# A change to a kernel

A Trainium2 kernel in Tile. Each change is traced through the code before it is run; then its result is given, and at the end why.

## The inputs

From the reference program:

~~~python
kernel_name = 'mk_adj_resnorm_d4_adj_256_0c1270'
~~~

The reference program's inputs, by name, type and shape:

~~~text
x: float32 [128, 128, 256]
adj: float32 [128, 128]
L0_gnn_W_lin: float32 [256, 256]
L0_gnn_W_val: float32 [256, 256]
L0_gnn_a: float32 [4, 64]
L0_gnn_W_out: float32 [256, 256]
L0_gnn_src: int32 [512]
L0_gnn_dst: int32 [512]
L1_gnn_W1: float32 [256, 512]
L1_gnn_W2: float32 [512, 1024]
L1_gnn_W3: float32 [1024, 256]
L2_gnn_W: float32 [3, 256, 256]
L2_gnn_bias: float32 [256]
L3_gnn_W1: float32 [512, 256]
L3_gnn_b1: float32 [512]
L3_gnn_g1: float32 [512]
L3_gnn_be1: float32 [512]
L3_gnn_W2: float32 [256, 512]
L3_gnn_b2: float32 [256]
L3_gnn_g2: float32 [256]
L3_gnn_be2: float32 [256]
~~~

## The kernel

This version passes the check below. Parts that the changes do not touch are left out, as marked.

~~~python
from contextlib import ExitStack
import concourse.bass as bass
import concourse.tile as tile
from concourse import mybir
from concourse.masks import make_identity
from concourse._compat import with_exitstack
F32 = mybir.dt.float32
I32 = mybir.dt.int32
AF = mybir.ActivationFunctionType
ALU = mybir.AluOpType
AX = mybir.AxisListType
PSUM = bass.MemoryType.PSUM
DRAM = bass.MemoryType.DRAM
SLOPE = 0.2
LOG_EPS = 1e-8
EPS = 1e-5
BIG = 1e38
DROP = -1e30
@with_exitstack
def gnn_stack(ctx: ExitStack, tc: tile.TileContext, x, adj, w_qv_t, a, w_out_t, src, dst,
              w1, w2, w3, l2_w, l2_bias, l3_w1_t, l3_b1, l3_g1, l3_be1, l3_w2_t, l3_b2, l3_g2, l3_be2, out):
    nc = tc.nc
    B, N, D = x.shape
    H, DH = a.shape
    E = src.shape[0]
    P = 128
    assert N == P and D == 2 * P and E == 4 * P and H * DH == D and DH == 64
    NE = E // P
    DC = D // P
    QB = 4
    NQ = B // QB
    R = QB * H
# ... lines 33 to 35 left out
    K3 = F3 // P
    const = ctx.enter_context(tc.tile_pool(name="const", bufs=1))
    dram = ctx.enter_context(tc.tile_pool(name="dram", bufs=1, space=DRAM))
    psum = ctx.enter_context(tc.tile_pool(name="psum", bufs=8, space=PSUM))
    def ctile(shape, name, dtype=F32, pool=const):
        return pool.tile(shape, dtype, tag=name, name=name)
    def ps(name):
        return psum.tile([P, 512], F32, tag="ps", name=name)
    x3_dram = [ctile([P, QB * D], f"x3d{q}", pool=dram) for q in range(NQ)]
    z_dram = [ctile([P, K3 * QB * N], f"zd{q}", pool=dram) for q in range(NQ)]
# ... lines 46 to 55 left out
    w2t = ctile([P, K3, D], "l3w2")
    sc1, sh1 = ctile([P, K3], "sc1"), ctile([P, K3], "sh1")
    sc2, sh2 = ctile([P, DC], "sc2"), ctile([P, DC], "sh2")
    bn_t = ctile([P, 8, 4], "bn_t")
    zpool = ctx.enter_context(tc.tile_pool(name="zpool", bufs=1))
    kept = {}
    def batch_norm(stats, c, vecs, scale, shift, slot):
        b, gamma, beta = (vecs[:, i, c:c + 1] for i in range(3))
        t = bn_t[:, slot]
        nc.vector.bn_aggr(t[:, 0:2], stats[:, c].rearrange("p q s -> p (q s)"))
        nc.scalar.activation(t[:, 2:3], t[:, 1:2], AF.Sqrt, bias=eps)
        nc.vector.tensor_scalar(t[:, 3:4], t[:, 0:1], b, b, op0=ALU.add, op1=ALU.subtract)
        nc.vector.reciprocal(t[:, 2:3], t[:, 2:3])
        nc.vector.tensor_mul(scale[:, c:c + 1], gamma, t[:, 2:3])
        nc.vector.scalar_tensor_tensor(shift[:, c:c + 1], t[:, 3:4], scale[:, c:c + 1], beta,
                                       op0=ALU.mult, op1=ALU.subtract, reverse1=True)
    def norm_stats(pool, r):
        n = r.shape[1]
        st = pool.tile([P, n, 6], F32, tag="ln_st", name="ln_st", bufs=3)
        mv = pool.tile([P, n, 2], F32, tag="ln_mv", name="ln_mv", bufs=3)
        for i in range(n):
            nc.vector.bn_stats(st[:, i, :], r[:, i, :])
        for i in range(n):
            nc.vector.bn_aggr(mv[:, i, :], st[:, i, :])
        return mv
    def norm_root(pool, mv):
        sd = pool.tile([P, mv.shape[1]], F32, tag="ln_sd", name="ln_sd", bufs=3)
        nc.scalar.activation(sd, mv[:, :, 1], AF.Sqrt, bias=eps)
        return sd
    def norm_apply(pool, r, mv, sd):
        n = r.shape[1]
        rs = pool.tile([P, n], F32, tag="ln_rs", name="ln_rs", bufs=3)
        nc.vector.reciprocal(rs, sd)
        for i in range(n):
            nc.vector.tensor_scalar(r[:, i, :], r[:, i, :], mv[:, i, 0:1], rs[:, i:i + 1],
                                    op0=ALU.subtract, op1=ALU.mult)
    def layer_norm(pool, r):
        mv = norm_stats(pool, r)
        norm_apply(pool, r, mv, norm_root(pool, mv))
    with ExitStack() as phase:
        cst = phase.enter_context(tc.tile_pool(name="cst", bufs=1))
        class Quad:
            pass
        quads = [Quad() for _ in range(NQ)]
        def cload(shape, name, ap, eng=None, dtype=F32, pool=cst):
            t = ctile(shape, name, dtype, pool)
            (eng or nc.sync).dma_start(t, ap)
            return t
        ws = phase.enter_context(tc.tile_pool(name="ws", bufs=2))
        wk = phase.enter_context(tc.tile_pool(name="wk", bufs=2))
        def load_x(q, tag="xr", bufs=3, pool=wk):
            t = pool.tile([P, QB, D], F32, tag=tag, name=f"{tag}{q}", bufs=bufs)
            nc.sync.dma_start(t, x[q * QB:(q + 1) * QB].rearrange("b n d -> n b d"))
            return t
        quads[0].xr = load_x(0)
# ... lines 111 to 125 left out
        def temp(name):
            return wk.tile([P, 512], F32, tag="t", name=name, bufs=6)
        def values_in(k, xg, copy=None):
            copy = copy or nc.vector.tensor_copy
            s = quads[k]
            s.xts = []
            for j in range(0, QB, 2):
                pt = ps("pt").rearrange("p (b c n) -> p b c n", b=2, c=DC)
                for t in range(2):
                    for c in range(DC):
                        nc.tensor.transpose(pt[:, t, c, :], xg[:, j + t, c * P:(c + 1) * P], ident)
                xt = temp("xt").rearrange("p (b c n) -> p b c n", b=2, c=DC)
                copy(xt, pt)
                s.xts.append(xt)
        def values(k, i, copy=None, queue=None):
            copy = copy or nc.vector.tensor_copy
            s = quads[k]
            if i == 0:
                s.qt = wk.tile([P, QB, D], F32, tag="xb", name=f"qt{k}", bufs=1)
                s.xv = ws.tile([P, QB, D], F32, tag="xv", name=f"xv{k}", bufs=3)
            pq = ps("pq")
            for c in range(DC):
                nc.tensor.matmul(pq, s.xts[i // 2][:, i % 2, c, :], wqv[:, c, :], start=(c == 0), stop=(c == DC - 1))
            nc.scalar.copy(s.qt[:, i, :], pq[:, :D])
            copy(s.xv[:, i, :], pq[:, D:])
            if i == QB - 1:
                s.qd = q_dram[k % 4]
                (queue or nc.sync).dma_start(s.qd, s.qt.rearrange("p b d -> p (b d)"))
        def gather(k, z=None):
            s = quads[k]
            s.z = z or [ws.tile([P, QB * D], F32, tag="zs", name=f"zs{k}_{c}", bufs=NE) for c in range(NE)]
            jobs = [(t, c) for t in range(2) for c in range(NE)]
            if k == 0:
                jobs = [(0, 0), (0, 1), (1, 0), (0, 2), (1, 1), (0, 3), (1, 2), (1, 3)]
            for t, c in jobs:
                idx, op = ((src_idx, ALU.bypass), (dst_idx, ALU.add))[t]
                nc.gpsimd.indirect_dma_start(out=s.z[c], out_offset=None, in_=s.qd,
                                             in_offset=bass.IndirectOffsetOnAxis(ap=idx[:, c:c + 1], axis=0),
                                             compute_op=op)
        def score(k, c):
            s = quads[k]
            if c == 0:
                s.es = ws.tile([P, NE, R], F32, tag="es", name=f"es{k}", bufs=1)
            z = s.z[c]
            nc.vector.scalar_tensor_tensor(z, z, SLOPE, z, op0=ALU.mult, op1=ALU.max)
            z3 = z.rearrange("p (b d) -> p b d", d=D)
            nc.vector.tensor_mul(z3, z3, a_bc.unsqueeze(1).to_broadcast([P, QB, D]))
            nc.vector.reduce_sum(s.es[:, c, :], z.rearrange("p (r d) -> p r d", d=DH), axis=AX.X)
            if c == NE - 1:
                nc.vector.tensor_add(s.es, s.es, log_col.unsqueeze(2).to_broadcast([P, NE, R]))
        def softmax_parts(k):
            s = quads[k]
            pe = ps("pe")
            for c in range(NE):
                nc.tensor.transpose(pe[:R, c * P:(c + 1) * P], s.es[:, c, :], ident)
            f = wk.tile([R, E], F32, tag="f", name="f", bufs=1)
            nc.vector.tensor_tensor_scan(f, reset_f, pe[:R, :], initial=0.0, op0=ALU.add, op1=ALU.max)
            yield
            m = wk.tile([R, E], F32, tag="m", name="m", bufs=1)
            nc.vector.tensor_tensor_scan(m[:, ::-1], reset_b[:, ::-1], f[:, ::-1], initial=0.0,
                                         op0=ALU.add, op1=ALU.max)
            yield
            e = wk.tile([R, E], F32, tag="e", name="e", bufs=1)
            nc.vector.tensor_sub(e, pe[:R, :], m)
            nc.scalar.activation(e, e, AF.Exp)
            yield
            nc.vector.tensor_tensor_scan(f, keep_f, e, initial=0.0, op0=ALU.mult, op1=ALU.add)
            yield
            nc.vector.tensor_tensor_scan(m[:, ::-1], keep_b[:, ::-1], f[:, ::-1], initial=0.0,
                                         op0=ALU.mult, op1=ALU.max)
            s.ex, s.den = e, m
        def attention(k):
            s = quads[k]
            pa = ps("pat")[:, :2 * NE * R].rearrange("p (s c r) -> p s c r", s=2, c=NE)
            for i, t in ((0, s.ex), (1, s.den)):
                for c in range(NE):
                    nc.tensor.transpose(pa[:, i, c, :], t[:, c * P:(c + 1) * P], ident[:R, :R])
            rden = wk.tile([P, NE, R], F32, tag="rden", name="rden", bufs=1)
            nc.vector.reciprocal(rden, pa[:, 1])
            s.at = wk.tile([P, NE, R], F32, tag="at", name="at", bufs=1)
            nc.vector.tensor_mul(s.at, rden, pa[:, 0])
        def scatter(k):
            s = quads[k]
            ad = att_dram[k % 2]
            for c in range(NE):
                nc.gpsimd.indirect_dma_start(out=ad, out_offset=bass.IndirectOffsetOnAxis(ap=att_idx[:, c:c + 1], axis=0),
                                             in_=s.at[:, c, :], in_offset=None)
            s.ad = wk.tile([P, N * R], F32, tag="ad", name=f"ad{k}", bufs=1)
            nc.sync.dma_start(s.ad, ad[:N * N, :].rearrange("(t s) r -> t (s r)", s=N))
        def by_row(k, j, copy=None):
            s = quads[k]
            if j == 0:
                s.adc = wk.tile([P, R, N], F32, tag="adc", name=f"adc{k}", bufs=1)
            (copy or nc.scalar.copy)(s.adc[:, j * H:(j + 1) * H, :],
                                     s.ad.rearrange("p (s r) -> p r s", r=R)[:, j * H:(j + 1) * H, :])
        def stage_a(k):
            s = quads[k]
            yts = []
            for j in range(0, QB, 2):
                py = ps("py").rearrange("p (b c n) -> p b c n", b=2, c=DC)
                for t in range(2):
                    for dc in range(DC):
                        for h in range(2):
                            r0 = (j + t) * H + dc * 2 + h
                            d0 = dc * P + h * DH
                            nc.tensor.matmul(py[h * DH:(h + 1) * DH, t, dc, :], s.xv[:, j + t, d0:d0 + DH], s.adc[:, r0, :],
                                             start=True, stop=True, tile_position=(0, h * DH))
                yt = temp("yt").rearrange("p (b c n) -> p b c n", b=2, c=DC)
                (nc.vector.tensor_copy if j else nc.scalar.copy)(yt, py)
                yts.append(yt)
            for j in range(0, QB, 2):
                po = ps("po").rearrange("p (b d) -> p b d", d=D)
                for t in range(2):
                    for dc in range(DC):
                        nc.tensor.matmul(po[:, t, :], yts[j // 2][:, t, dc, :], wo[:, dc, :],
                                         start=(dc == 0), stop=(dc == DC - 1))
                xj = s.xr[:, j:j + 2, :]
                nc.vector.tensor_add(xj, xj, po)
                layer_norm(wk, xj)
        def mix1(k, j):
            s = quads[k]
            pm = ps("pm").rearrange("p (b c n) -> p b c n", b=2, c=DC)
            for t in range(2):
                for dc in range(DC):
                    nc.tensor.matmul(pm[:, t, dc, :], s.xr[:, j + t, dc * P:(dc + 1) * P], wt_t,
                                     start=True, stop=True)
            mx = temp("mx").rearrange("p (b c n) -> p b c n", b=2, c=DC)
            nc.scalar.copy(mx, pm)
            if j == 0:
                s.mx = {}
                s.h1 = {}
                s.m2 = m2_tile()
            s.mx[j] = mx
        def first(k, i):
            s = quads[k]
            ph = ps("ph")
            for dc in range(DC):
                nc.tensor.matmul(ph, s.mx[i // 2 * 2][:, i % 2, dc, :], w1_sb[:, dc, :],
                                 start=(dc == 0), stop=(dc == DC - 1))
            h1 = temp("h1")
            nc.scalar.activation(h1, ph, AF.Relu)
            s.h1[i] = h1
        B11, B21, B22, T1, T2, T3, T4 = range(7)
        def m2_tile():
            return wk.tile([P, 7, 2, 2, N], F32, tag="m2", name="m2", bufs=1)
        def mix2(k, i):
            s = quads[k]
            pm = ps("pm2").rearrange("p (r c n) -> p r c n", r=2, n=N)
            for c in range(K1):
                nc.tensor.matmul(pm[:, c // 2, c % 2, :], s.h1[i][:, c * P:(c + 1) * P], wt_t, start=True, stop=True)
            m2 = [s.m2[:, t, :, i % 2, :] for t in range(7)]
            if i < 2:
                nc.vector.tensor_copy(s.m2[:, B11:B21 + 1, :, i, :], pm)
                return
            nc.scalar.copy(m2[B22], pm[:, 1])
            nc.vector.tensor_sub(m2[T1], pm[:, 0], m2[B11])
            nc.vector.tensor_sub(m2[T3], m2[B22], pm[:, 0])
            nc.vector.tensor_sub(m2[T2], m2[B22], m2[T1])
            nc.vector.tensor_sub(m2[T4], m2[B21], m2[T2])
        def second_sums():
            a11, a12 = w2_sb[:, :2, :512], w2_sb[:, 2:, :512]
            a21, a22 = w2_sb[:, :2, 512:], w2_sb[:, 2:, 512:]
            s1, s2, s4 = (w2_s[:, i] for i in range(3))
            nc.gpsimd.tensor_add(s1, a21, a22)
            nc.gpsimd.tensor_sub(s2, s1, a11)
            nc.gpsimd.tensor_sub(a21, a11, a21)
            nc.gpsimd.tensor_sub(s4, a12, s2)
            second.blocks = {"A11": a11, "A12": a12, "A22": a22, "S1": s1, "S2": s2, "S3": a21, "S4": s4}
        def second(k, between):
            s = quads[k]
            s.h2 = [wk.tile([P, 2, QB, N], F32, tag="h2", name=f"h2_{g}", bufs=4) for g in range(4)]
            y, z, x = [None] * 2, [None] * 2, [None] * 2
            p1, u2, u3 = [None] * 2, [None] * 2, [None] * 2
            def product(bank, g, blk_a, blk_b):
                new = bank[g] is None
                if new:
                    bank[g] = ps("ph2").rearrange("p (i b n) -> p i b n", i=2, b=2)
                wa = second.blocks[blk_a]
                for i in range(2):
                    f = (2 * g + i) * P
                    for c in range(2):
                        nc.tensor.matmul(bank[g][:, i].rearrange("p b n -> p (b n)"), wa[:, c, f:f + P],
                                         s.m2[:, blk_b, c].rearrange("p b n -> p (b n)"),
                                         start=new and i == 0 and c == 0, stop=i == 1 and c == 1,
                                         skip_group_check=True)
            def keep(to, g, name):
                to[g] = temp(name).rearrange("p (i b n) -> p i b n", i=2, b=2)
                nc.scalar.copy(to[g], y[g])
            def block(g, row, col):
                return s.h2[2 * row + g][:, :, 2 * col:2 * col + 2, :]
            def total(g, row, col, bank, kept_):
                nc.vector.tensor_add(block(g, row, col), bank[g], kept_[g])
            def relu(g, row, col, src_=None):
                h = block(g, row, col)
                nc.scalar.activation(h, h if src_ is None else src_, AF.Relu)
            def after(i):
                for f in between.get(i, ()):
                    f()
            product(y, 0, "A11", B11)
            keep(p1, 0, "p1")
            after(0)
            product(z, 0, "S1", T1)
            after(1)
            product(y, 1, "A11", B11)
            keep(p1, 1, "p1")
            after(2)
            product(y, 0, "S2", T2)
            keep(u2, 0, "u2")
            after(3)
            product(x, 0, "A12", B21)
            total(0, 0, 0, x, p1)
            after(4)
            product(y, 1, "S2", T2)
            keep(u2, 1, "u2")
            relu(0, 0, 0)
            after(5)
            product(y, 0, "S3", T3)
            keep(u3, 0, "u3")
            total(0, 1, 1, z, u3)
            after(6)
            product(z, 1, "S1", T1)
            relu(0, 1, 1)
            after(7)
            product(y, 1, "S3", T3)
            keep(u3, 1, "u3")
            total(1, 1, 1, z, u3)
            after(8)
            product(y, 0, "A22", T4)
            relu(0, 1, 0, y[0])
            relu(1, 1, 1)
            after(9)
            product(z, 0, "S4", B22)
            total(0, 0, 1, z, u2)
            after(10)
            product(y, 1, "A22", T4)
            relu(1, 1, 0, y[1])
            relu(0, 0, 1)
            after(11)
            product(x, 1, "A12", B21)
            total(1, 0, 0, x, p1)
            after(12)
            product(z, 1, "S4", B22)
            total(1, 0, 1, z, u2)
            relu(1, 0, 0)
            relu(1, 0, 1)
            after(13)
        def third(k, j, between=None):
            s = quads[k]
            p3 = ps("p3")
            for t in range(2):
                if t and between:
                    between()
                for f in range(K2):
                    nc.tensor.matmul(p3[:, t * D:(t + 1) * D], s.h2[f // 2][:, f % 2, j + t, :], w3_sb[:, f, :],
                                     start=(f == 0), stop=(f == K2 - 1))
            s3 = temp("s3")
            nc.scalar.copy(s3, p3)
            if j == 0:
                s.s3 = {}
            s.s3[j] = s3
        def third_mix(k, j):
            s = quads[k]
            po = ps("po1")
            nc.tensor.matmul(po, wt_t, s.s3[j], start=True, stop=True)
            xj = s.xr[:, j:j + 2, :]
            nc.vector.tensor_add(xj, xj, po.rearrange("p (b d) -> p b d", d=D))
            s.mv = norm_stats(wk, xj)
        def third_norm(k, j):
            s = quads[k]
            xj = s.xr[:, j:j + 2, :]
            norm_apply(wk, xj, s.mv, norm_root(wk, s.mv))
            if j == 0:
                s.xb = wk.tile([P, QB, D], F32, tag="xb", name=f"xb{k}", bufs=1)
            nc.gpsimd.tensor_add(s.xb[:, j:j + 2, :], xj, bias.unsqueeze(1).to_broadcast([P, 2, D]))
        def stage_e(k):
            s = quads[k]
            mss, po, pt = {}, None, None
            def mix(i):
                nonlocal pt
                ms = wk.tile([P, 3 * DC * N], F32, tag="ms", name="ms").rearrange("p (k c n) -> p k c n", k=3, c=DC)
                pm = ps("pm3").rearrange("p (c k n) -> p c k n", c=DC, k=2)
                for dc in range(DC):
                    nc.tensor.matmul(pm[:, dc].rearrange("p k n -> p (k n)"), s.xr[:, i, dc * P:(dc + 1) * P],
                                     split_t.rearrange("p k n -> p (k n)"), start=True, stop=True)
                nc.scalar.copy(ms[:, 1:3].rearrange("p k c n -> p c k n"), pm)
                pt = ps("pt3")[:, :DC * N].rearrange("p (c n) -> p c n", c=DC)
                for dc in range(DC):
                    nc.tensor.transpose(pt[:, dc, :], s.xr[:, i, dc * P:(dc + 1) * P], ident)
                nc.vector.tensor_mul(ms[:, 0], pt, diag_bc.unsqueeze(1).to_broadcast([P, DC, N]))
                mss[i] = ms
            def prod(i):
                nonlocal po
                if i % 2 == 0:
                    po = ps("po2").rearrange("p (b d) -> p b d", d=D)
                for n3, (t, dc) in enumerate((t, dc) for t in range(3) for dc in range(DC)):
                    nc.tensor.matmul(po[:, i % 2, :], mss[i][:, t, dc, :], l2w[:, t, dc, :],
                                     start=(n3 == 0), stop=(n3 == 3 * DC - 1))
                if i % 2:
                    xj = s.xr[:, i - 1:i + 1, :]
                    nc.vector.tensor_add(xj, s.xb[:, i - 1:i + 1, :], po)
            mix(0)
            mix(1)
            prod(0)
            mix(2)
            prod(1)
            mix(3)
            layer_norm(wk, s.xr[:, 0:2, :])
            prod(2)
            prod(3)
            layer_norm(wk, s.xr[:, 2:4, :])
            nc.sync.dma_start(x3_dram[k], s.xr.rearrange("p b d -> p (b d)"))
        def stage_f(k):
            s = quads[k]
            ag = [wk.tile([P, 3 * DC * N], F32, tag="ms", name="ag")[:, :QB * N] for _ in range(DC)]
            pas = [ps("pa") for _ in range(DC)]
            for i0, dc in ((i0, dc) for i0 in range(0, QB, 2) for dc in range(DC)):
                for i in (i0, i0 + 1):
                    nc.tensor.matmul(pas[dc][:, i * N:(i + 1) * N], s.xr[:, i, dc * P:(dc + 1) * P], ahat_t,
                                     start=True, stop=True)
            for dc, pa in enumerate(pas):
                if dc == 0:
                    nc.scalar.copy(ag[dc], pa)
                else:
                    nc.vector.tensor_copy(ag[dc], pa)
            s.ag = ag
        def hidden(k, c):
            s = quads[k]
            if c == 0:
                s.zt = zpool.tile([P, K3, QB * N], F32, tag="z", name="z", bufs=1)
            ph = ps("ph3")
            for dc in range(DC):
                nc.tensor.matmul(ph, l3w1[:, dc, c * P:(c + 1) * P], s.ag[dc],
                                 start=(dc == 0), stop=(dc == DC - 1))
            if k < NQ - 1:
                nc.scalar.copy(s.zt[:, c, :], ph)
            nc.vector.bn_stats(st1[:, c, k, :], ph)
            if k == NQ - 1:
                kept["z"] = s.zt
                batch_norm(st1, c, bn1, sc1, sh1, c)
                nc.scalar.activation(s.zt[:, c, :], ph, AF.Relu, bias=sh1[:, c:c + 1], scale=sc1[:, c:c + 1])
            elif c == K3 - 1:
                nc.sync.dma_start(z_dram[k], s.zt.rearrange("p c n -> p (c n)"))
        cst2 = phase.enter_context(tc.tile_pool(name="cst2", bufs=1))
# ... lines 469 to 473 left out
        l2w = ctile([P, 3, DC, D], "l2w", pool=cst2)
        bias = ctile([P, D], "bias", pool=cst2)
        l3w1 = ctile([P, DC, F3], "l3w1", pool=cst2)
        halves_left = []
        def scratch(name, dtype=F32):
            if not halves_left:
                t = wk.tile([P, 2, E], F32, tag="h2", name=name, bufs=4)
                halves_left.extend((t[:, 1], t[:, 0]))
            t = halves_left.pop()
            return t if dtype == F32 else t.bitcast(dtype)
        def iteration(k):
            a, c, b, e, g = k - 1, k, k + 1, k + 2, k + 3
            has_a, has_c, has_b, has_e, has_g = a >= 0, c < NQ, b < NQ, e < NQ, g < NQ
            first_one = k == 0
            if has_b and b > 2:
                quads[b].xr = load_x(b)
            if has_a:
                stage_e(a)
            if has_c:
                between = {i: [] for i in range(14)}
                if first_one:
                    between[1] += [lambda: attention(b), lambda: scatter(b)]
                if has_e:
                    for c_, i in enumerate((0, 5, 9, 13)):
                        between[i].append(lambda c_=c_: score(e, c_))
                if has_b:
                    for j, i in enumerate((3, 6, 10, 13)):
                        between[i].append(lambda j=j: by_row(b, j))
                second(c, between)
            if has_g and not first_one:
                values_in(g, quads[g].xg)
                if g + 1 < NQ:
                    quads[g + 1].xg = load_x(g + 1, "xg", 1, ws)
            if has_a:
                stage_f(a)
            steps = softmax_parts(e) if has_e else iter(())
            for i in range(QB):
                if has_g and not first_one:
                    values(g, i)
                if i in (1, 3):
                    next(steps, None)
            for i in range(K3):
                if has_a:
                    hidden(a, i)
                next(steps, None)
            if has_g:
                gather(g)
            if has_b:
                stage_a(b)
            if has_e:
                attention(e)
                scatter(e)
            if has_c:
                third(c, 0)
                if has_b:
                    third(c, 2)
                    third_mix(c, 0)
                    mix1(b, 0)
                    third_norm(c, 0)
                else:
                    third(c, 2, lambda: third_mix(c, 0))
                    third_norm(c, 0)
                third_mix(c, 2)
            if has_b:
                mix1(b, 2)
                first(b, 0)
            if has_c:
                third_norm(c, 2)
            if has_b:
                for i in range(QB):
                    if i + 1 < QB:
                        first(b, i + 1)
                    mix2(b, i)
        def start():
            cols_i = wk.tile([P, 2, NE], I32, tag="cols_i", name="cols_i", bufs=1)
            rows_i = [scratch(f"row_i{t}", I32) for t in range(2)]
# ... lines 550 to 554 left out
            pos = scratch("pos")
            nc.gpsimd.iota(pos, pattern=[[1, E]], base=0, channel_multiplier=0,
                           allow_small_or_imprecise_dtypes=True)
            small = [wk.tile([P, NE], F32, tag=f"small{i}", name=f"small{i}", bufs=1) for i in range(8)]
            pos_col, key_col, rank, pair_col, count, again, picked, weight = small
            nc.gpsimd.iota(pos_col, pattern=[[P, NE]], base=0, channel_multiplier=1,
                           allow_small_or_imprecise_dtypes=True)
            zero = m2_tile().rearrange("p t c b n -> p (t c b n)")[:, :N * R]
            nc.gpsimd.memset(zero, 0.0)
            nc.vector.memset(keep_f, 0.0)
            nc.vector.memset(keep_b, 0.0)
            ends = wk.tile([P, 4, NE], F32, tag="ends", name="ends", bufs=1)
            nc.vector.tensor_copy(ends[:, :2, :], cols_i)
            nc.vector.scalar_tensor_tensor(key_col, ends[:, 0, :], float(E), pos_col, op0=ALU.mult, op1=ALU.add)
            adj_idx = wk.tile([P, NE], I32, tag="adj_idx", name="adj_idx", bufs=1)
# ... lines 570 to 579 left out
            src_wide = wk.tile([P, NE, R], F32, tag="src_wide", name="src_wide", bufs=1)
# ... lines 581 to 592 left out
            def sorted_columns(t):
                pc = ps("pcol")[:, :NE * 2].rearrange("p (c t) -> p c t", t=2)
                for c in range(NE):
                    for i in range(NE):
                        nc.tensor.matmul(pc[:, c, :], perm[:, i, c * P:(c + 1) * P], ends[:, t:t + 2, i],
                                         start=(i == 0), stop=(i == NE - 1))
                return pc
# ... lines 600 to 611 left out
            z2 = zpool.tile([P, 2, QB * D], F32, tag="z", name="z_1", bufs=1)
# ... lines 613 to 674 left out
            pr = ps("diag_ps")[:, :N]
            nc.tensor.matmul(pr, ones, diag, start=True, stop=True)
            nc.vector.tensor_copy(diag_bc, pr)
            nc.vector.tensor_add(an, a_sb, ident)
            sums = wk.tile([P, 6], F32, tag="sums", name="sums", bufs=1)
            nc.vector.tensor_mul(diag, an, ident)
            nc.vector.reduce_sum(sums[:, 0:1], an, axis=AX.X)
            nc.vector.reduce_sum(sums[:, 1:2], diag, axis=AX.X)
            pr = ps("col_ps")[:, :1]
            nc.tensor.matmul(pr, an, ones[:, 0:1], start=True, stop=True)
            nc.vector.tensor_add(sums[:, 2:3], sums[:, 0:1], pr)
            nc.vector.tensor_sub(sums[:, 3:4], sums[:, 2:3], sums[:, 1:2])
            nc.scalar.activation(sums[:, 4:5], sums[:, 3:4], AF.Sqrt)
            dinv = sums[:, 5:6]
            nc.vector.reciprocal(dinv, sums[:, 4:5])
            nc.vector.tensor_scalar(diag, an, dinv, None, op0=ALU.mult)
            pr = ps("half_ps")[:, :N]
            nc.tensor.transpose(pr, diag, ident)
            nc.vector.tensor_scalar(ahat_t, pr, dinv, None, op0=ALU.mult)
            gather(2)
            second_sums()
            for c in range(NE - 1):
                score(1, c)
            for j in range(QB):
                by_row(0, j, nc.vector.tensor_copy if j % 2 else None)
            stage_a(0)
            values_in(3, xg3, nc.scalar.copy)
            quads[4].xg = load_x(4, "xg", 1, ws)
            for i in range(QB):
                values(3, i)
            score(1, NE - 1)
            nc.sync.dma_start(l3w1, l3_w1_t.rearrange("(c p) f -> p c f", p=P))
            nc.sync.dma_start(w2t, l3_w2_t.rearrange("(c p) f -> p c f", p=P))
            mix1(0, 0)
            mix1(0, 2)
            steps = softmax_parts(1)
            first(0, 0)
            next(steps)
            for i in range(QB):
                if i + 1 < QB:
                    first(0, i + 1)
                mix2(0, i)
                next(steps, None)
        with tc.manual_schedule(engines=None):
            start()
            for k in range(NQ + 1):
                iteration(k)
    with ExitStack() as phase:
        bufs = phase.enter_context(tc.tile_pool(name="bufs", bufs=1))
        cst = phase.enter_context(tc.tile_pool(name="cst3", bufs=1))
        keep = phase.enter_context(tc.tile_pool(name="keep", bufs=1))
        wk = phase.enter_context(tc.tile_pool(name="wk3", bufs=2))
        st2 = ctile([P, DC, NQ, 6], "st2", pool=cst)
        NB = 14
        def buf(name):
            return bufs.tile([P, 2 * QB * N], F32, tag="buf", name=name, bufs=NB)
        def load_z(q):
            if q == NQ - 1:
                return [kept["z"][:, 2 * h:2 * h + 2, :] for h in range(2)]
            z = [buf(f"zl{q}_{h}").rearrange("p (c n) -> p c n", c=2) for h in range(2)]
            zq = z_dram[q].rearrange("p (c n) -> p c n", c=K3)
            for h in range(2):
                nc.sync.dma_start(z[h], zq[:, 2 * h:2 * h + 2, :])
            return z
        order = [NQ - 1] + list(range(NQ - 1))
        outs = {}
        diag2 = ctile([P, DC, P], "diag2", pool=cst)
        shift_bc = ctile([P, D], "shift_bc", pool=cst)
        wide = ctile([P, DC, P], "wide", pool=cst)
        def halves(q, o, ag):
            nc.scalar.activation(ag[:, o, :2 * N], ag[:, o, :2 * N], AF.Identity, bias=sh2[:, o:o + 1],
                                 scale=sc2[:, o:o + 1])
        def spread(o):
            nc.vector.tensor_scalar(wide[:, o, :], ident, sh2[:, o:o + 1], None, op0=ALU.mult)
            nc.vector.tensor_scalar(diag2[:, o, :], ident, sc2[:, o:o + 1], None, op0=ALU.mult)
        with tc.manual_schedule(engines=None):
            for q in order:
                z = load_z(q)
                if q < NQ - 1:
                    for c in range(K3):
                        zc = z[c // 2][:, c % 2, :]
                        nc.scalar.activation(zc, zc, AF.Relu, bias=sh1[:, c:c + 1], scale=sc1[:, c:c + 1])
                ag = keep.tile([P, DC, QB * N], F32, tag=f"agg{q}", name=f"agg{q}", bufs=1)
                po = [ps("po3") for _ in range(DC)]
                jobs = [(o, c) for o in range(DC) for c in range(K3)]
                if q == NQ - 1:
                    jobs = [(o, c) for c in range(K3) for o in range(DC)]
                for o, c in jobs:
                    nc.tensor.matmul(po[o], w2t[:, c, o * P:(o + 1) * P], z[c // 2][:, c % 2, :],
                                     start=(c == 0), stop=(c == K3 - 1))
                for o in range(DC):
                    nc.vector.bn_stats(st2[:, o, q, :], po[o])
                    if q == order[-1]:
                        batch_norm(st2, o, bn2, sc2, sh2, K3 + o)
                        halves(0, o, outs[0])
                        spread(o)
                    nc.vector.tensor_copy(ag[:, o, :], po[o])
                outs[q] = ag
            x3s, sums, mvs, coefs = {}, {}, {}, {}
            def load_x3(q):
                x3s[q] = buf(f"x3l{q}").rearrange("p (b d) -> p b d", b=QB)
                nc.sync.dma_start(x3s[q], x3_dram[q].rearrange("p (b d) -> p b d", b=QB))
            def scaled(q):
                ag = outs[q]
                pt = [ps("pt3").rearrange("p (b d) -> p b d", d=D) for _ in range(2)]
                for o in range(DC):
                    if q > 0:
                        halves(q, o, ag)
                    for j in range(2):
                        nc.tensor.transpose(pt[0][:, j, o * P:(o + 1) * P], ag[:, o, j * N:(j + 1) * N], ident)
                if q == 0:
                    pr = ps("shift_ps")[:, :D]
                    nc.tensor.matmul(pr, ones, wide.rearrange("p o n -> p (o n)"), start=True, stop=True)
                    nc.scalar.copy(shift_bc, pr)
                nc.gpsimd.tensor_add(x3s[q][:, 2:, :], x3s[q][:, 2:, :], shift_bc.unsqueeze(1).to_broadcast([P, 2, D]))
                for j in range(2):
                    for o in range(DC):
                        nc.tensor.matmul(pt[1][:, j, o * P:(o + 1) * P], ag[:, o, (j + 2) * N:(j + 3) * N], diag2[:, o, :],
                                         start=(j == 0 and o == 0), stop=False, skip_group_check=True)
                nc.tensor.matmul(pt[1], ident, x3s[q][:, 2:, :], start=False, stop=True, skip_group_check=True)
                sums[q] = pt
            def moments(q, half):
                if half == 0:
                    mvs[q] = wk.tile([P, QB, 2], F32, tag="mv3", name="mv3", bufs=3)
                    moments.st = wk.tile([P, QB, 6], F32, tag="st3", name="st3", bufs=2)
# ... lines 800 to 805 left out
            def coefficients(q):
                rs = wk.tile([P, QB], F32, tag="rs3", name="rs3", bufs=2)
                nm = wk.tile([P, QB], F32, tag="nm3", name="nm3", bufs=2)
                nc.vector.reciprocal(rs, coefs[q])
                nc.vector.scalar_tensor_tensor(nm, mvs[q][:, :, 0], -1.0, rs, op0=ALU.mult, op1=ALU.mult)
                coefs[q] = (rs, nm)
# ... lines 812 to 830 left out
            for q in range(NQ + 1):
# ... lines 832 to 840 left out
                if q < NQ:
                    moments(q, 1)
                    sd = wk.tile([P, QB], F32, tag="sd3", name="sd3", bufs=2)
                    nc.scalar.activation(sd, mvs[q][:, :, 1], AF.Sqrt, bias=eps)
                    coefs[q] = sd
def kernel(**inputs):
# ... lines 847 to 876 left out
    for name, a in given.items():
        a = _np.ascontiguousarray(a)
        arrays[f"in_{name}_dram"] = a
        args.append(nc.dram_tensor(f"in_{name}_dram", a.shape, _mybir.dt.from_np(a.dtype), kind="ExternalInput").ap())
    o = nc.dram_tensor("out_0_dram", given["x"].shape, _mybir.dt.float32, kind="ExternalOutput").ap()
# ... lines 882 to 886 left out
~~~

## The check

Each version is built for the chip and then run in the instruction-level simulator with its race detector on. The run must end, and the outputs must be finite and agree with the reference within bounds. A version can fail by a data race, a semaphore race, a deadlock, NaN or inf, wrong values, a read of memory that it has not written, or a refusal by the build. The simulator fills memory that was never written with NaN and refuses most reads of bytes that still belong to an earlier tile. Tile gives a tile its slot at its first write; tiles of one tag take their slots in the order in which the code first writes them, while other ready work may be reordered; a deadlock over slots is found when the kernel is built.

## Change 1, to the kernel above

~~~diff
--- before.py
+++ after.py
@@ -231,7 +231,7 @@
                             nc.tensor.matmul(py[h * DH:(h + 1) * DH, t, dc, :], s.xv[:, j + t, d0:d0 + DH], s.adc[:, r0, :],
                                              start=True, stop=True, tile_position=(0, h * DH))
                 yt = temp("yt").rearrange("p (b c n) -> p b c n", b=2, c=DC)
-                (nc.vector.tensor_copy if j else nc.scalar.copy)(yt, py)
+                nc.scalar.copy(yt, py)
                 yts.append(yt)
             for j in range(0, QB, 2):
                 po = ps("po").rearrange("p (b d) -> p b d", d=D)
@@ -280,16 +280,18 @@
             nc.scalar.copy(m2[B22], pm[:, 1])
             nc.vector.tensor_sub(m2[T1], pm[:, 0], m2[B11])
             nc.vector.tensor_sub(m2[T3], m2[B22], pm[:, 0])
+        def late_sums(k):
+            m2 = [quads[k].m2[:, t].rearrange("p c b n -> p c (b n)") for t in range(7)]
             nc.vector.tensor_sub(m2[T2], m2[B22], m2[T1])
             nc.vector.tensor_sub(m2[T4], m2[B21], m2[T2])
         def second_sums():
             a11, a12 = w2_sb[:, :2, :512], w2_sb[:, 2:, :512]
             a21, a22 = w2_sb[:, :2, 512:], w2_sb[:, 2:, 512:]
             s1, s2, s4 = (w2_s[:, i] for i in range(3))
-            nc.gpsimd.tensor_add(s1, a21, a22)
-            nc.gpsimd.tensor_sub(s2, s1, a11)
-            nc.gpsimd.tensor_sub(a21, a11, a21)
-            nc.gpsimd.tensor_sub(s4, a12, s2)
+            nc.vector.tensor_add(s1, a21, a22)
+            nc.vector.tensor_sub(s2, s1, a11)
+            nc.vector.tensor_sub(a21, a11, a21)
+            nc.vector.tensor_sub(s4, a12, s2)
             second.blocks = {"A11": a11, "A12": a12, "A22": a22, "S1": s1, "S2": s2, "S3": a21, "S4": s4}
         def second(k, between):
             s = quads[k]
@@ -324,49 +326,49 @@
             product(y, 0, "A11", B11)
             keep(p1, 0, "p1")
             after(0)
-            product(z, 0, "S1", T1)
-            after(1)
             product(y, 1, "A11", B11)
             keep(p1, 1, "p1")
+            after(1)
+            product(x, 0, "A12", B21)
+            total(0, 0, 0, x, p1)
             after(2)
+            product(z, 0, "S1", T1)
+            after(3)
             product(y, 0, "S2", T2)
             keep(u2, 0, "u2")
-            after(3)
-            product(x, 0, "A12", B21)
-            total(0, 0, 0, x, p1)
             after(4)
             product(y, 1, "S2", T2)
             keep(u2, 1, "u2")
             relu(0, 0, 0)
             after(5)
+            product(x, 1, "A12", B21)
+            total(1, 0, 0, x, p1)
+            after(6)
             product(y, 0, "S3", T3)
             keep(u3, 0, "u3")
             total(0, 1, 1, z, u3)
-            after(6)
+            relu(1, 0, 0)
+            after(7)
             product(z, 1, "S1", T1)
-            relu(0, 1, 1)
-            after(7)
+            after(8)
             product(y, 1, "S3", T3)
             keep(u3, 1, "u3")
             total(1, 1, 1, z, u3)
-            after(8)
+            relu(0, 1, 1)
+            after(9)
             product(y, 0, "A22", T4)
             relu(0, 1, 0, y[0])
-            relu(1, 1, 1)
-            after(9)
+            after(10)
             product(z, 0, "S4", B22)
             total(0, 0, 1, z, u2)
-            after(10)
+            relu(1, 1, 1)
+            after(11)
             product(y, 1, "A22", T4)
             relu(1, 1, 0, y[1])
             relu(0, 0, 1)
-            after(11)
-            product(x, 1, "A12", B21)
-            total(1, 0, 0, x, p1)
             after(12)
             product(z, 1, "S4", B22)
             total(1, 0, 1, z, u2)
-            relu(1, 0, 0)
             relu(1, 0, 1)
             after(13)
         def third(k, j, between=None):
@@ -397,7 +399,7 @@
             if j == 0:
                 s.xb = wk.tile([P, QB, D], F32, tag="xb", name=f"xb{k}", bufs=1)
             nc.gpsimd.tensor_add(s.xb[:, j:j + 2, :], xj, bias.unsqueeze(1).to_broadcast([P, 2, D]))
-        def stage_e(k):
+        def stage_e(k, late=None):
             s = quads[k]
             mss, po, pt = {}, None, None
             def mix(i):
@@ -425,6 +427,8 @@
                     nc.vector.tensor_add(xj, s.xb[:, i - 1:i + 1, :], po)
             mix(0)
             mix(1)
+            if late is not None:
+                late_sums(late)
             prod(0)
             mix(2)
             prod(1)
@@ -483,38 +487,37 @@
             return t if dtype == F32 else t.bitcast(dtype)
         def iteration(k):
             a, c, b, e, g = k - 1, k, k + 1, k + 2, k + 3
-            has_a, has_c, has_b, has_e, has_g = a >= 0, c < NQ, b < NQ, e < NQ, g < NQ
-            first_one = k == 0
+            has_c, has_b, has_e, has_g = c < NQ, b < NQ, e < NQ, g < NQ
             if has_b and b > 2:
                 quads[b].xr = load_x(b)
-            if has_a:
-                stage_e(a)
+            if a > 0:
+                stage_e(a, c if has_c else None)
+            elif has_c:
+                late_sums(c)
             if has_c:
                 between = {i: [] for i in range(14)}
-                if first_one:
-                    between[1] += [lambda: attention(b), lambda: scatter(b)]
                 if has_e:
-                    for c_, i in enumerate((0, 5, 9, 13)):
+                    for c_, i in enumerate((0, 2, 7)):
                         between[i].append(lambda c_=c_: score(e, c_))
                 if has_b:
-                    for j, i in enumerate((3, 6, 10, 13)):
+                    for j, i in enumerate((1, 3, 8, 10)):
                         between[i].append(lambda j=j: by_row(b, j))
+                if has_g:
+                    between[11].append(lambda: values_in(g, quads[g].xg))
                 second(c, between)
-            if has_g and not first_one:
-                values_in(g, quads[g].xg)
-                if g + 1 < NQ:
-                    quads[g + 1].xg = load_x(g + 1, "xg", 1, ws)
-            if has_a:
-                stage_f(a)
+                if has_e:
+                    score(e, NE - 1)
+            if has_g and g + 1 < NQ:
+                quads[g + 1].xg = load_x(g + 1, "xg", 1, ws)
+            stage_f(a)
             steps = softmax_parts(e) if has_e else iter(())
             for i in range(QB):
-                if has_g and not first_one:
+                if has_g:
                     values(g, i)
-                if i in (1, 3):
+                if i > 1:
                     next(steps, None)
             for i in range(K3):
-                if has_a:
-                    hidden(a, i)
+                hidden(a, i)
                 next(steps, None)
             if has_g:
                 gather(g)
@@ -540,10 +543,44 @@
             if has_c:
                 third_norm(c, 2)
             if has_b:
-                for i in range(QB):
-                    if i + 1 < QB:
-                        first(b, i + 1)
-                    mix2(b, i)
+                firsts(b)
+        def firsts(b):
+            for i in range(QB):
+                if i + 1 < QB:
+                    first(b, i + 1)
+                mix2(b, i)
+        def iteration_0():
+            late_sums(0)
+            between = {i: [] for i in range(14)}
+            between[1] = [lambda: attention(1), lambda: scatter(1)]
+            for c, i in enumerate((2, 5, 7)):
+                between[i].append(lambda c=c: score(2, c))
+            second(0, between)
+            score(2, NE - 1)
+            gather(3)
+            third(0, 0)
+            steps = softmax_parts(2)
+            next(steps)
+            for j in (0, 1):
+                by_row(1, j)
+            third(0, 2)
+            next(steps)
+            for j in (2, 3):
+                by_row(1, j)
+            third_mix(0, 0)
+            third_norm(0, 0)
+            third_mix(0, 2)
+            third_norm(0, 2)
+            stage_a(1)
+            for _ in steps:
+                pass
+            attention(2)
+            scatter(2)
+            stage_e(0)
+            mix1(1, 0)
+            mix1(1, 2)
+            first(1, 0)
+            firsts(1)
         def start():
             cols_i = wk.tile([P, 2, NE], I32, tag="cols_i", name="cols_i", bufs=1)
             rows_i = [scratch(f"row_i{t}", I32) for t in range(2)]
@@ -691,17 +728,16 @@
             pr = ps("half_ps")[:, :N]
             nc.tensor.transpose(pr, diag, ident)
             nc.vector.tensor_scalar(ahat_t, pr, dinv, None, op0=ALU.mult)
+            values_in(3, xg3, nc.scalar.copy)
+            for i in range(QB):
+                values(3, i, nc.scalar.copy)
+            quads[4].xg = load_x(4, "xg", 1, ws)
             gather(2)
-            second_sums()
             for c in range(NE - 1):
                 score(1, c)
             for j in range(QB):
                 by_row(0, j, nc.vector.tensor_copy if j % 2 else None)
             stage_a(0)
-            values_in(3, xg3, nc.scalar.copy)
-            quads[4].xg = load_x(4, "xg", 1, ws)
-            for i in range(QB):
-                values(3, i)
             score(1, NE - 1)
             nc.sync.dma_start(l3w1, l3_w1_t.rearrange("(c p) f -> p c f", p=P))
             nc.sync.dma_start(w2t, l3_w2_t.rearrange("(c p) f -> p c f", p=P))
@@ -710,6 +746,7 @@
             steps = softmax_parts(1)
             first(0, 0)
             next(steps)
+            second_sums()
             for i in range(QB):
                 if i + 1 < QB:
                     first(0, i + 1)
@@ -717,7 +754,8 @@
                 next(steps, None)
         with tc.manual_schedule(engines=None):
             start()
-            for k in range(NQ + 1):
+            iteration_0()
+            for k in range(1, NQ + 1):
                 iteration(k)
     with ExitStack() as phase:
         bufs = phase.enter_context(tc.tile_pool(name="bufs", bufs=1))
@@ -725,9 +763,9 @@
         keep = phase.enter_context(tc.tile_pool(name="keep", bufs=1))
         wk = phase.enter_context(tc.tile_pool(name="wk3", bufs=2))
         st2 = ctile([P, DC, NQ, 6], "st2", pool=cst)
-        NB = 14
-        def buf(name):
-            return bufs.tile([P, 2 * QB * N], F32, tag="buf", name=name, bufs=NB)
+        NZ, NT = 8, 4
+        def buf(name, tag="zbuf"):
+            return bufs.tile([P, 2 * QB * N], F32, tag=tag, name=name, bufs=NZ if tag == "zbuf" else NT)
         def load_z(q):
             if q == NQ - 1:
                 return [kept["z"][:, 2 * h:2 * h + 2, :] for h in range(2)]
@@ -736,7 +774,6 @@
             for h in range(2):
                 nc.sync.dma_start(z[h], zq[:, 2 * h:2 * h + 2, :])
             return z
-        order = [NQ - 1] + list(range(NQ - 1))
         outs = {}
         diag2 = ctile([P, DC, P], "diag2", pool=cst)
         shift_bc = ctile([P, D], "shift_bc", pool=cst)
@@ -748,31 +785,127 @@
             nc.vector.tensor_scalar(wide[:, o, :], ident, sh2[:, o:o + 1], None, op0=ALU.mult)
             nc.vector.tensor_scalar(diag2[:, o, :], ident, sc2[:, o:o + 1], None, op0=ALU.mult)
         with tc.manual_schedule(engines=None):
-            for q in order:
-                z = load_z(q)
-                if q < NQ - 1:
-                    for c in range(K3):
-                        zc = z[c // 2][:, c % 2, :]
-                        nc.scalar.activation(zc, zc, AF.Relu, bias=sh1[:, c:c + 1], scale=sc1[:, c:c + 1])
-                ag = keep.tile([P, DC, QB * N], F32, tag=f"agg{q}", name=f"agg{q}", bufs=1)
+            ws_ = ctile([P, 4, 2, P], "l3w2_s", pool=cst)
+            a11, a12, a21, a22 = (w2t[:, 2 * h:2 * h + 2, o * P:(o + 1) * P] for o in range(2) for h in range(2))
+            s1, s2, s3, s4 = (ws_[:, i] for i in range(4))
+            def relu(z, c):
+                zc = z[c // 2][:, c % 2, :]
+                nc.scalar.activation(zc, zc, AF.Relu, bias=sh1[:, c:c + 1], scale=sc1[:, c:c + 1])
+            def out_tile(q):
+                outs[q] = keep.tile([P, DC, QB * N], F32, tag=f"agg{q}", name=f"agg{q}", bufs=1)
+                return outs[q]
+            def plain(q, z, jobs, last=False):
+                ag = out_tile(q)
                 po = [ps("po3") for _ in range(DC)]
-                jobs = [(o, c) for o in range(DC) for c in range(K3)]
-                if q == NQ - 1:
-                    jobs = [(o, c) for c in range(K3) for o in range(DC)]
                 for o, c in jobs:
                     nc.tensor.matmul(po[o], w2t[:, c, o * P:(o + 1) * P], z[c // 2][:, c % 2, :],
                                      start=(c == 0), stop=(c == K3 - 1))
                 for o in range(DC):
                     nc.vector.bn_stats(st2[:, o, q, :], po[o])
-                    if q == order[-1]:
+                    if last:
                         batch_norm(st2, o, bn2, sc2, sh2, K3 + o)
                         halves(0, o, outs[0])
                         spread(o)
                     nc.vector.tensor_copy(ag[:, o, :], po[o])
-                outs[q] = ag
+            class Pair:
+                pass
+            def begin(q):
+                d = Pair()
+                d.q = q
+                lower, upper = buf(f"zl{q}_0"), buf(f"zl{q + 1}_0")
+                d.z = [[lower, None], [upper, None]]
+                d.z[0][1], d.z[1][1] = buf(f"zl{q}_1"), buf(f"zl{q + 1}_1")
+                for h in range(2):
+                    for t in range(2):
+                        nc.sync.dma_start(d.z[t][h], z_dram[q + t][:, h * 2 * QB * N:(h + 1) * 2 * QB * N])
+                d.z = [[t.rearrange("p (c n) -> p c n", c=2) for t in row] for row in d.z]
+                (d.b11, d.b21), (d.b12, d.b22) = d.z
+                return d
+            def sums_of(d, i):
+                if i == 0:
+                    d.t = [buf(f"t{j}", "tbuf").rearrange("p (c n) -> p c n", c=2) for j in range(4)]
+                    nc.vector.tensor_sub(d.t[0], d.b12, d.b11)
+                elif i == 1:
+                    nc.vector.tensor_sub(d.t[1], d.b22, d.t[0])
+                elif i == 2:
+                    nc.gpsimd.tensor_sub(d.t[2], d.b22, d.b12)
+                else:
+                    nc.vector.tensor_sub(d.t[3], d.b21, d.t[1])
+            def product(bank, wa, zb, new):
+                for c in range(2):
+                    nc.tensor.matmul(bank, wa[:, c, :], zb[:, c, :], start=new and c == 0, stop=c == 1,
+                                     skip_group_check=True)
+            def kept_copy(d, name):
+                t = bufs.tile([P, QB * N], F32, tag="part", name=name, bufs=3)
+                nc.scalar.copy(t, d.y)
+                return t
+            def result(d, o, t, bank=None, part=None):
+                ag = outs[d.q + t][:, o, :]
+                if bank is None:
+                    nc.scalar.copy(ag, d.y)
+                else:
+                    nc.vector.tensor_add(ag, bank, part)
+                nc.vector.bn_stats(st2[:, o, d.q + t, :], ag)
+            def relus(d, i):
+                if d:
+                    for c in (0, 1):
+                        relu(d.z[i % 2], 2 * (i // 2) + c)
+            def pair(d, old, new):
+                if d:
+                    d.y, d.x, d.zb = ps("y3"), ps("x3p"), ps("z3")
+                    for t in range(2):
+                        out_tile(d.q + t)
+                    product(d.y, a11, d.b11, True)
+                    d.p1 = kept_copy(d, "p1_3")
+                    sums_of(d, 1)
+                    sums_of(d, 2)
+                if old:
+                    product(old.y, a22, old.t[3], False)
+                    result(old, 1, 0)
+                if d:
+                    sums_of(d, 3)
+                    product(d.zb, s1, d.t[0], True)
+                    relus(new, 0)
+                if old:
+                    product(old.zb, s4, old.b22, False)
+                    result(old, 0, 1, old.zb, old.u2)
+                if d:
+                    product(d.y, s2, d.t[1], False)
+                    d.u2 = kept_copy(d, "u2_3")
+                    relus(new, 1)
+                    if new:
+                        sums_of(new, 0)
+                    product(d.x, a12, d.b21, True)
+                    result(d, 0, 0, d.x, d.p1)
+                    relus(new, 2)
+                    product(d.y, s3, d.t[2], False)
+                    d.u3 = kept_copy(d, "u3_3")
+                    result(d, 1, 1, d.zb, d.u3)
+                    relus(new, 3)
+            nc.vector.tensor_add(s1, a21, a22)
+            nc.vector.tensor_sub(s2, s1, a11)
+            nc.vector.tensor_sub(s3, a11, a21)
+            nc.vector.tensor_sub(s4, a12, s2)
+            pairs = [begin(0)]
+            for i in range(4):
+                relus(pairs[0], i)
+            sums_of(pairs[0], 0)
+            plain(NQ - 1, load_z(NQ - 1), [(o, c) for c in range(K3) for o in range(DC)])
+            for q in range(0, NQ - 2, 2):
+                if q + 2 < NQ - 2:
+                    pairs.append(begin(q + 2))
+                else:
+                    z_last = load_z(NQ - 2)
+                d, n = q // 2, len(pairs)
+                pair(pairs[d], pairs[d - 1] if d else None, pairs[d + 1] if d + 1 < n else None)
+            for c in range(K3):
+                relu(z_last, c)
+            pair(None, pairs[-1], None)
+            plain(NQ - 2, z_last, [(o, c) for o in range(DC) for c in range(K3)], True)
             x3s, sums, mvs, coefs = {}, {}, {}, {}
+            NB = NZ + NT
             def load_x3(q):
-                x3s[q] = buf(f"x3l{q}").rearrange("p (b d) -> p b d", b=QB)
+                x3s[q] = buf(f"x3l{q}", "zbuf" if q % NB < NZ else "tbuf").rearrange("p (b d) -> p b d", b=QB)
                 nc.sync.dma_start(x3s[q], x3_dram[q].rearrange("p (b d) -> p b d", b=QB))
             def scaled(q):
                 ag = outs[q]
~~~

### Trace

**1. The diff, hunk by hunk.**
- `stage_a`: both `yt` copies go to ScalarE. Tag `t`, PSUM tag `ps`.
- `mix2` / `late_sums`: the T2 and T4 subtractions leave `mix2` and run once over the whole m2 blocks.
- `second_sums`: four GpSimd operations become VectorE operations.
- `second`: new product order over the banks y, z, x.
- `stage_e`: optional `late_sums`.
- `iteration` / `iteration_0` / `firsts`: a separate first trip. Scores, `by_row` and `values_in` move. Tags `es`, `ad`, `adc`, `xb`, `ms`, `zs`.
- `start`: `values_in(3)`, `values(3, i)` and the xg load move ahead of `gather(2)`, `score(1)`, `by_row(0)` and `stage_a(0)`. Tags `xb`, `xv`, `t`, `ps`. `second_sums` moves later.
- Last phase: tag `buf` splits into `zbuf` (8) and `tbuf` (4), and pairs use the seven-product scheme. New tags `part` (3) and `l3w2_s`.

**2. `second`, arithmetic.** Do the reordered accumulations still form the same sums? y[0] takes A11·B11 (kept as p1), then S2·T2 (u2), S3·T3 (u3) and A22·T4. z[0] takes S1·T1, is read by `total(0, 1, 1, z, u3)`, then takes S4·B22 before `total(0, 0, 1, z, u2)`. x[1] with A12 now comes after `keep(p1, 1, "p1")`, so p1[1] exists. `start=new and i == 0 and c == 0` issues one clear per bank. The later half finds its bits clear and overwrites, as the Trainium skill's PSUM page describes. Closed.

**3. `second`, temps and banks.** The temps are p1 twice, u2 twice and u3 twice, six of `bufs=6`. At `after(11)`, `values_in` wants two more. p1[0] was last read by `total(0, 0, 0, x, p1)` and p1[1] by `total(1, 0, 0, x, p1)`, both earlier. The banks are y0, y1, x0, z0, x1, z1, then two `pt`, which makes eight. Closed.

**4. `late_sums` operands.** T2 = B22 − T1 and T4 = B21 − T2. B22 and T1 are written by `mix2(·, 2)` and `mix2(·, 3)`, which end before `late_sums`, and B21 by `mix2(·, 0)` and `mix2(·, 1)`. The readers are the S2 and A22 products, after `late_sums`. In `iteration(1)`, a = 0 takes the `elif`, so T2 and T4 of quad 1 are written. Closed.

**5. `second_sums` on VectorE.** All operands are in SBUF on 128 partitions. `nc.vector.tensor_sub(a21, a11, a21)` follows `tensor_add(s1, a21, a22)`, and `second.blocks` is set before `second(0, …)`. Closed.

**6. `iteration_0`, single-slot tags.** `attention(1)` reads ex and den before `softmax_parts(2)` reuses e and m. `es` of quad 2 is first written at `after(2)`, after `softmax_parts(1)` transposed the old one. `by_row(1, 0..3)` all precede `scatter(2)`, which reuses `ad`. The `pe` of quad 2 stays live over p3, two po1, two py and two po: eight tiles with itself, and the following `pat` comes after its last read. `gather(3)` follows `score(2, NE - 1)`, so the four `zs` are free. Closed.

**7. `softmax_parts` in `iteration`.** There are four yields, so five resumptions are needed. `if i > 1` gives two and the K3 loop gives four (`kept["z"][:, 2 * h:2 * h + 2, :]` for h in 0, 1 fits K3 = 4). `s.ex` and `s.den` are set before `attention(e)`. Closed.

**8. `start`, tag `xv`.** Does `values(3, i)` still find a slot? The allocation is `s.xv = ws.tile([P, QB, D], F32, tag="xv", name=f"xv{k}", bufs=3)`, unchanged by the diff. Its only printed reader is `stage_a`: `nc.tensor.matmul(py[...], s.xv[:, j + t, d0:d0 + DH], s.adc[:, r0, :], ...)`.

The `values` calls for quads 0, 1 and 2 are in lines left out. However, `stage_a(0)`, `stage_a(1)` and later `stage_a(2)` read their xv, `gather(2)` needs `quads[2].qd`, and `values` is the only printed writer of both.

Before the change the order is `stage_a(0)`, then `values(3, i)`. At that point xv0 has had its last read, and the live set is xv1, xv2, xv3: three of three. A middle trip of `iteration` has b, e, g = k+1, k+2, k+3 live: again three.

After the change the order is `values(3, i, nc.scalar.copy)`, `gather(2)`, `score(1, c)`, `by_row(0, j, …)`, `stage_a(0)`. At the first write of xv3, xv0 still awaits `stage_a(0)`, xv1 awaits `stage_a(1)` in `iteration_0`, and xv2 awaits a later trip. Four tiles want three slots.

**9. Can the fourth tile simply wait?** `copy(s.xv[:, i, :], pq[:, D:])` is now a ScalarE instruction. It needs xv0's release, and that release depends on the matmuls of `stage_a(0)`. Those matmuls read all of `s.adc`. `by_row(0, j, nc.vector.tensor_copy if j % 2 else None)` puts j = 0 and j = 2 on `nc.scalar.copy`, which the code places after the blocked xv3 copy. The Trainium skill's ScalarE/PSUM material states that the ScalarE queue is strict FIFO.

So the cycle is: xv3 copy → release of xv0 → `stage_a(0)` matmuls → adc rows 0 and 2 → ScalarE copies behind the xv3 copy. The block runs under `with tc.manual_schedule(engines=None):`, whose name and the hand interleaving indicate code order on the engines.

If ready work could pass the blocked copy, `by_row(0)` and `stage_a(0)` might go first: the four `pq` banks hold four of eight, leaving room for py and po. That escape depends on the scheduler's freedom under this context, which the printed lines do not settle.

**10. `start`, other tags of the moved block.** qt3 takes tag `xb` after qt2's DMA, and quad 4's xg load follows `values_in(3)`. These are fine and do not break the cycle.

**11. Last phase, slots.** `begin(2)` fills `zbuf` to eight. `begin(4)` waits for pair 0. Its first three loads replace b11, b12 and b21, already read, and the fourth replaces b22, released by `product(old.zb, s4, old.b22, False)`. `relus(new, 0)` before that product needs only the first load. In `tbuf`, each t is rewritten after the old product that read it: t[3] by `sums_of(d, 3)`, after `product(old.y, a22, old.t[3], False)`. `part` holds p1, u2, u3, and the old u2 is read before the new `u2_3`. Closed.

**12. Last phase, values.** `a11, a12, a21, a22` unpack with o outer and h inner, matching output row and contraction half. C11 = p1 + A12·B21, C22 = u3 + S1·T1, C12 = u2 + z after S4·B22, and C21 = y after A22·T4. Every `outs[q]` and `st2` entry is written. Closed.

**13. Weighing.** The one open fault is the moved `values(3)`: four live `xv` tiles on three slots, with the wait closing into a cycle through ScalarE. It is met when the kernel is built, before any value is computed. The remaining doubt is whether the scheduler may let `by_row(0)` pass the blocked copy. The forecast is a deadlock over slots.

Verdict before the run: it deadlocks (chance of passing: 12 in 100).

### Result

The version deadlocked.

~~~text
DeadlockException: Deadlock detected!
Tile xv3_592 (needed by I-597, InstTensorCopy from kernel.py::150) is waiting for a slot of tag 'xv' of pool 'ws' (bufs=3); all of that tag's slots are held by xv0_265, xv1_357, xv2_488.
If the tiles on a line above must be live at the same time, raise bufs= for their tag or give some of them another tag.
  line 1015, in kernel: with _tile.TileContext(nc) as tc:
~~~

## Trying a fix

Steps 8 and 9 found it: xv3_592, first written by I-597, finds xv0_265, xv1_357 and xv2_488 holding all three slots of tag `xv`. The moved `values(3, ...)` loop set it off. Its writes must follow `stage_a(0)`; reordering takes no SBUF, unlike `bufs=4`.

~~~diff
--- before.py
+++ after.py
@@ -730,6 +730,4 @@
             nc.vector.tensor_scalar(ahat_t, pr, dinv, None, op0=ALU.mult)
             values_in(3, xg3, nc.scalar.copy)
-            for i in range(QB):
-                values(3, i, nc.scalar.copy)
             quads[4].xg = load_x(4, "xg", 1, ws)
             gather(2)
@@ -739,4 +737,6 @@
                 by_row(0, j, nc.vector.tensor_copy if j % 2 else None)
             stage_a(0)
+            for i in range(QB):
+                values(3, i, nc.scalar.copy)
             score(1, NE - 1)
             nc.sync.dma_start(l3w1, l3_w1_t.rearrange("(c p) f -> p c f", p=P))
~~~

After `stage_a(0)` xv0 has had its last read, so xv1, xv2 and xv3 fill three slots; later trips also hold three. `values_in(3)` stays early, so its two `t` tiles overlap the two `yt`: four of six. `gather(3)` still follows the write of `q_dram[3]`. The remaining risk is a fault hidden behind this one: the last phase adds `part` and `l3w2_s`, about 2 KiB net per partition, and left-out lines use its buffers. Chance of passing: 77 in 100.

The patched version passed the check.

The run confirms, in the build and the simulator only, that xv3 fits three slots once `stage_a(0)` precedes it. The patch cures the fault and gives up the early place of the `values(3, i, nc.scalar.copy)` loop. Neither `bufs=4` nor a third place for the loop was tried. No printed line calls `load_x3`, so that left-out lines use the buffers of the last phase is inferred.

## Why change 1 failed

The rule comes from the text of the check and from the message: a tile takes its slot at its first write, and a tag holds at most `bufs` live tiles. The kernel before the change was protected by calling `stage_a(0)` ahead of `values(3, i)`, so that the oldest `xv` tile had been read for the last time when the new one was written.

On a chip. The build stops while the instructions are being ordered, so no program exists and nothing reaches a chip.

The trace in hindsight. Steps 8 and 9 decided it, and both hold. The build's refusal settles the doubt in step 9 that ready work might pass the blocked copy: no such order was found. The message also confirms that xv1 and xv2 were live, which step 8 inferred because the earlier `values` calls are in left-out lines. It does not print the chain through ScalarE, which stays likely.

To carry over. When a change moves a producer earlier past the last reader of an older tile of the same tag, count the live tiles at the new first write against `bufs`. Then check whether that reader waits, directly or through other engines and slots, for work placed behind the blocked write.
